# A change to a kernel

A Trainium2 kernel in raw Bass. Each change is traced through the code before it is run; then its result is given, and at the end why.

## The inputs

The reference program's inputs, by name, type and shape:

~~~text
L0_attn_x: float32 [4, 1024, 256]
L0_attn_qkv_w: float32 [256, 768]
L0_attn_qkv_b: float32 [768]
L0_attn_gate_w: float32 [256, 256]
L0_attn_gate_b: float32 [256]
L0_attn_ln_g: float32 [256]
L0_attn_ln_b: float32 [256]
L0_ffn_w_q: float32 [256, 512]
L0_ffn_w_k: float32 [256, 512]
L0_ffn_w_gate: float32 [256, 64]
L0_ffn_value_experts: float32 [8, 8, 256, 64]
L0_ffn_output_experts: float32 [8, 8, 64, 256]
L1_attn_Wq: float32 [256, 256]
L1_attn_bq: float32 [256]
L1_attn_Wk: float32 [256, 256]
L1_attn_bk: float32 [256]
L1_attn_Wv: float32 [256, 256]
L1_attn_bv: float32 [256]
L1_attn_Wo: float32 [256, 256]
L1_attn_bo: float32 [256]
L1_attn_dp_w1: float32 [256, 128]
L1_attn_dp_b1: float32 [128]
L1_attn_ln_g: float32 [128]
L1_attn_ln_b: float32 [128]
L1_attn_dp_w2: float32 [128, 1]
L1_attn_dp_b2: float32 [1]
L1_attn_g_w1: float32 [1, 16]
L1_attn_g_b1: float32 [16]
L1_attn_g_w2: float32 [16, 1]
L1_attn_g_b2: float32 [1]
L1_ffn_w1_w: float32 [1024, 256]
L1_ffn_w1_s: float32 [1024]
L1_ffn_w2_w: float32 [1024, 256]
L1_ffn_w2_s: float32 [1024]
L1_ffn_h1_w: float32 [1024, 1024]
L1_ffn_h1_s: float32 [1024]
L1_ffn_h2_w: float32 [1024, 1024]
L1_ffn_h2_s: float32 [1024]
L1_ffn_w3_w: float32 [256, 1024]
L1_ffn_w3_s: float32 [256]
~~~

## The kernel

This version passes the check below. Parts that the changes do not touch are left out, as marked.

~~~python
from collections import namedtuple
from contextlib import ExitStack
import numpy as np
import concourse.bass as bass
from concourse import mybir
ALU = mybir.AluOpType
ACT = mybir.ActivationFunctionType
F32 = mybir.dt.float32
F32R = mybir.dt.float32r
BF16 = mybir.dt.bfloat16
AX_X = mybir.AxisListType.X
P = 128
D = 256
KC = D // P
SEQS = 4
T = 1024
NT = T // P
HALF = 512
# ... lines 19 to 27 left out
HID = 1024
HC = HID // P
class Memory:
    def __init__(self, nc, ctx):
        def sb(name, shape, dt=F32):
            return ctx.enter_context(nc.sbuf_tensor("sb_" + name, shape, dt))
        self.ps = ctx.enter_context(nc.psum_tensor("sums", [P, 8 * HALF], F32))
        self.x = sb("x", [P, NT, D])
        self.nx = sb("nx", [P, NT, D])
        self.stats, self.moments = sb("stats", [P, NT, 6]), sb("moments", [P, NT, 2])
# ... lines 38 to 40 left out
        self.weights_copy, self.weights_copied, self.weights_given = None, None, []
        self.misfit = sb("misfit", [P, 1])
# ... lines 43 to 46 left out
class Chain:
    def __init__(self, engine, sem):
        self.engine, self.sem, self.n = engine, sem, 0
    def __call__(self, instruction):
        self.n += 1
        instruction.then_inc(self.sem, 1)
        self.engine.wait_ge(self.sem, self.n)
# ... lines 54 to 58 left out
FETCH = " nx_in nx_stats nx_moments nx_sd nx_chain nx_ready"
# ... lines 60 to 66 left out
def fetch_load(sp, m, s, src):
    sp.dma_start(m.nx[:, :, :], src).then_inc(s.nx_in, 16)
def fetch_stats(dve, m, s):
    dve.wait_ge(s.nx_in, 16)
    for t in range(NT):
        last = dve.bn_stats(m.stats[:, t, :], m.nx[:, t, :])
    last.then_inc(s.nx_stats, 1)
    dve.wait_ge(s.nx_stats, 1)
    for t in range(NT):
        last = dve.bn_aggr(m.moments[:, t, :], m.stats[:, t, :])
    last.then_inc(s.nx_moments, 1)
def fetch_sd(act, m, s):
    act.wait_ge(s.nx_moments, 1)
    act.activation(m.sd[:, :], m.moments[:, :, 1], ACT.Sqrt, bias=m.eps[:, 0:1]).then_inc(s.nx_sd, 1)
# ... lines 81 to 83 left out
def fetch_scale(dve, m, s, t):
    dve.tensor_scalar(m.nx[:, t, :], m.nx[:, t, :], m.moments[:, t, 0:1], m.rstd[:, t:t + 1],
                      ALU.subtract, ALU.mult).then_inc(s.nx_ready, 1)
# ... lines 87 to 93 left out
        def _(sp):
            if src is not None:
                fetch_load(sp, m, s, src)
            load(sp)
        @block.tensor
        def _(pe):
            if by_tensor:
                by_tensor(pe)
        @block.vector
        def _(dve):
            if begin:
                begin(dve)
            if src is not None:
                fetch_stats(dve, m, s)
                fetch_norm(dve, m, s)
            if by_vector:
                by_vector(dve)
        @block.scalar
        def _(act):
            if src is not None:
                fetch_sd(act, m, s)
            if by_scalar:
                by_scalar(act)
        @block.gpsimd
        def _(pool):
            if by_pool:
                by_pool(pool)
    with nc.Block() as block:
        @block.gpsimd
        def _(pool):
            clear(pool, s)
        @block.sync
        def _(sp):
            copy_weights(sp, m)
def copy_weights(sp, m):
    at = 0
    for given in m.weights_given:
        _p, c, n = given.shape
        sp.dma_start(m.weights_copy[:, at:at + c * n], given.rearrange("p c n -> p (c n)")).then_inc(m.weights_copied, 16)
# ... lines 133 to 153 left out
def entry_residual(pool, m, s):
    pool.tensor_copy(m.x[:, :, :], m.nx[:, :, :]).then_inc(s.x_copied, 1)
# ... lines 156 to 162 left out
def layer1(nc, ctx, m, I, src, dst):
    sb = lambda name, shape, dt=F32: ctx.enter_context(nc.sbuf_tensor("l1_" + name, shape, dt))
# ... lines 165 to 186 left out
    def begin(dve):
        dve.memset(m.eps[:, :], EPS).then_inc(ld.made, 1)
        dve.memset(m.misfit[:, :], 0.0).then_inc(ld.made, 1)
# ... lines 190 to 200 left out
    with nc.Fori(0, SEQS) as b:
# ... lines 202 to 204 left out
            def _(pool):
                clear(pool, s2)
                for j in range(2 * NG):
                    n, c = divmod(j // 2, KC)
                    pool.wait_ge(s.exp_ready, j + 1)
                    out = (kT if j % 2 == 0 else qT)[:, c, n * HALF:(n + 1) * HALF]
                    pool.wait_ge(s.relu_ready, j + 1)
                    pool.tensor_tensor(out, out, neg[:, j, :], ALU.add).then_inc(s.qkT_ready, 1)
            @block.sync
            def _(sp):
                sp.dma_start(m.x[:, :, :], src[b]).then_inc(s.x_in, 16)
                sp.wait_ge(s.x_in, 16)
# ... lines 217 to 242 left out
            def _(act):
                entry_copy(act, m, s, xT, affine=(lng, lnb))
                for g in range(NG):
                    c = g % KC
                    act.wait_ge(s.gate_mm, g + 1)
                    act.activation(gate[:, g, :], bank(m.ps, 2 + g % 2), ACT.Tanh, scale=0.5,
                                   bias=hbgate[:, c:c + 1]).then_inc(s.gate_read, 1)
                    for j in (2 * g, 2 * g + 1):
                        act.wait_ge(s.min_ready, j + 1)
                        act.activation(neg[:, j, :], neg[:, j, :], ACT.Exp).then_inc(s.exp_ready, 1)
# ... lines 253 to 273 left out
        with nc.Block() as block:
            s = s2
            @block.gpsimd
            def _(pool):
                clear(pool, s1)
                for k in range(NT):
                    pool.wait_ge(s.score_copied, k + 1)
                    diag = AT[:, k, k * P:(k + 1) * P]
                    pool.affine_select(out=diag, in_=diag, compare_op=ALU.is_ge, fill=0.0, base=0, pattern=[[1, P]],
                                       channel_multiplier=-1).then_inc(s.masked, 1)
            @block.tensor
            def _(pe):
                for k in range(NT + 1):
                    if k < NT:
                        if k >= 2:
                            pe.wait_ge(s.score_copied, k - 1)
                        for lo, hi in halves(k * P, T):
                            for c in range(KC):
                                last = pe.matmul(bank(m.ps, 2 * (k % 2), lo, hi), kT[:, c, k * P:(k + 1) * P],
                                                 qT[:, c, lo:hi], start=(c == 0), stop=(c == KC - 1))
                        last.then_inc(s.score_mm, 1)
                    if k >= 1:
                        t = k - 1
                        pe.wait_ge(s.masked, t + 1)
                        if t >= 2:
                            pe.wait_ge(s.y_ready, t - 1)
                        for k2 in range(t + 1):
                            last = pe.matmul(bank(m.ps, 4 + t % 2, 0, D + 2), AT[:, k2, t * P:(t + 1) * P], v[:, k2, :],
                                             start=(k2 == 0), stop=(k2 == t))
                        last.then_inc(s.out_mm, 1)
            @block.scalar
            def _(act):
                for k in range(NT):
                    if k == 4:
                        fetch_sd(act, m, s)
                    act.wait_ge(s.score_mm, k + 1)
                    act.copy(AT[:, k, k * P:T], bank(m.ps, 2 * (k % 2), k * P, T)).then_inc(s.score_copied, 1)
            @block.vector
            def _(dve):
                fetch_stats(dve, m, s)
                for t in range(NT):
                    if t == 4:
                        fetch_norm(dve, m, s)
                    dve.wait_ge(s.out_mm, t + 1)
                    dve.tensor_scalar(den[:, t, 0:1], bank(m.ps, 4 + t % 2, D, D + 1), DEN_EPS, None, ALU.add).then_inc(s.den, 1)
                    dve.wait_ge(s.den, t + 1)
                    dve.reciprocal(den[:, t, 1:2], den[:, t, 0:1]).then_inc(s.rden, 1)
                    dve.wait_ge(s.rden, t + 1)
                    dve.scalar_tensor_tensor(y[:, t, :], bank(m.ps, 4 + t % 2, 0, D), den[:, t, 1:2], m.x[:, t, :],
                                             ALU.mult, ALU.add).then_inc(s.y_ready, 1)
            @block.sync
            def _(sp):
                fetch_load(sp, m, s, src[(b + 1) % SEQS])
                store(sp, s, y, dst[b])
    return ld, s0, s1, s2
ENTRY2 = "transposed xT_ready logits exp_in exp_out chain gm_ready"
# ... lines 330 to 337 stand in the diff
    sb = lambda name, shape, dt=F32: ctx.enter_context(nc.sbuf_tensor("l2_" + name, shape, dt))
    wq, wk, wg = sb("wq", [P, KC, H0 * DH0]), sb("wk", [P, KC, H0 * DH0]), sb("wg", [P, KC, H0 * NE])
# ... lines 340 to 349 left out
    RK, RT = 4, 4
# ... lines 351 to 358 left out
    quarters = lambda x: x.rearrange("p a (r n) -> p (a r) n", n=HALF)
    rhi, rlo = quarters(qst[:, 0:2, :]), quarters(qrow[:, 0:2, :])
# ... lines 361 to 366 stand in the diff
    vhi, vlo = by_row(kst[:, 2:4, :]), by_row(krow[:, 2:4, :])
    gates_hi = od[:, 1, 0:N].bitcast(F32R)
# ... lines 369 to 383 left out
    s3 = signals(nc, ctx, "l2_out", OUT2)
    s4 = signals(nc, ctx, "l2_entry", ENTRY2)
    sf = signals(nc, ctx, "l2_next", FETCH)
# ... lines 387 to 396 left out
    def entry_turn(pe, t):
        if t:
            pe.wait_ge(s4.xT_ready, t)
        for c in range(KC):
            last = pe.transpose(bank(m.ps, ENTRY, c * P, (c + 1) * P), m.nx[:, t, c * P:(c + 1) * P], m.ident[:, :])
        last.then_inc(s4.transposed, 1)
    def entry_take(act, t):
        act.wait_ge(s4.transposed, t + 1)
        act.copy(xT[:, :, t * P:(t + 1) * P], bank(m.ps, ENTRY, 0, D).rearrange("p (c q) -> p c q", c=KC)).then_inc(s4.xT_ready, 1)
# ... lines 406 to 415 left out
    def gate_steps(dve):
        step = Chain(dve, s4.chain)
# ... lines 418 to 423 left out
        return [clamped, lambda: None, raised,
                lambda: step(dve.reciprocal(g[:, :], z[:, :])),
                lambda: step(dve.tensor_reduce(top[:, :], by_head(g), AX_X, ALU.max)),
# ... lines 427 to 429 left out
                lambda: step(dve.tensor_reduce(win[:, :], by_head(first), AX_X, ALU.max)),
                lambda: step(dve.tensor_tensor(by_head(first), by_head(first), every(win), ALU.is_equal)),
                lambda: dve.tensor_tensor(gm[:, :], first[:, :], g[:, :], ALU.mult).then_inc(s4.gm_ready, 1)]
    def x_hi(act, t):
        cols = slice(t * P, (t + 1) * P)
        act.wait_ge(s4.xT_ready, t + 1)
        act.copy(xhi[:, :, cols], xT[:, :, cols]).then_inc(s1.x_hi, 1)
    def x_lo(dve, t):
        cols = slice(t * P, (t + 1) * P)
        dve.wait_ge(s1.x_hi, t + 1)
        dve.tensor_tensor(xlo[:, :, cols], xT[:, :, cols], xhi[:, :, cols].bitcast(F32), ALU.subtract).then_inc(s1.x_parts, 1)
    def first_value_hi(act):
        act.copy(vhi[:, 0, :, :], ve[:, 0, :, :]).then_inc(s1.ve_hi, 1)
    def first_value_lo(dve, c):
        if c == 0:
            dve.wait_ge(s1.ve_hi, 1)
        part = dve.tensor_tensor(vlo[:, 0, c, :], ve[:, 0, c, :], vhi[:, 0, c, :].bitcast(F32), ALU.subtract)
        if c == KC - 1:
            part.then_inc(s1.ve_lo, 1)
# ... lines 449 to 463 left out
    def by_scalar(act):
# ... lines 465 to 469 left out
        act.wait_ge(ld.weights, 16 * 7)
# ... lines 471 to 476 stand in the diff
                         pick[:, :].unsqueeze(2).to_broadcast([P, H0 * NE, DH0])).then_inc(ld.sel, 1)
    fetch_first(nc, m, s0, src[0], load, by_tensor=by_tensor, by_vector=by_vector, by_scalar=by_scalar, by_pool=by_pool)
    def warm(pe, at, times):
        for _ in range(times):
            pe.matmul(bank(m.ps, at), sel[:, 0, :], sel[:, 0:HALF // P, :], start=True, stop=True)
    def mask(pe, i):
        c, e, n = blocks[i]
        pe.matmul(bank(m.ps, mask_bank(i)), sel[:, c * NE + e, :], gmT[:, n * HALF:(n + 1) * HALF],
                  start=True, stop=True).then_inc(s3.mask_mm, 1)
    def route(dve, i):
        c, e, n = blocks[i]
        dve.wait_ge(s3.mask_mm, i + 1)
        if i >= RT:
            dve.wait_ge(s3.routed_lo, i - RT + 1)
        dve.tensor_tensor(routed[:, i % RT, :], oT[:, c, n * HALF:(n + 1) * HALF], bank(m.ps, mask_bank(i)),
                          ALU.mult).then_inc(s3.routed, 1)
    def route_hi(act, i):
        act.wait_ge(s3.routed, i + 1)
        if i >= RT:
            act.wait_ge(s3.out_mm, i - RT + 1)
        act.copy(rhi[:, i % RT, :], routed[:, i % RT, :]).then_inc(s3.routed_hi, 1)
    def route_lo(pool, i):
        pool.wait_ge(s3.routed_hi, i + 1)
        if i >= RT:
            pool.wait_ge(s3.out_mm, i - RT + 1)
        pool.tensor_tensor(rlo[:, i % RT, :], routed[:, i % RT, :], rhi[:, i % RT, :].bitcast(F32),
                           ALU.subtract).then_inc(s3.routed_lo, 1)
# ... lines 504 to 513 left out
    def hi_parts(act, c, j):
# ... lines 515 to 517 left out
        for odd in (0, 1):
            got, slot = bank(m.ps, PROJ, 0, HALF, half(odd)), (2 * c + odd) % RK
            if kind == "k":
                act.copy(kst[half(odd), slot, cols], got)
# ... lines 522 to 539 left out
    def values():
# ... lines 541 to 550 left out
        with nc.Block() as block:
            @block.sync
            def _(sp):
                for h in range(2, H0):
                    sp.wait_ge(s.ve_lo, h - 1)
                    sp.dma_start(ve[:, h % 2, :, :], I["ve2"][:, :, h]).then_inc((s.even_ve_in, s.odd_ve_in)[h % 2], 16)
# ... lines 557 to 587 left out
            def _(act):
                def expert_hi(h):
                    if h >= 2:
                        act.wait_ge((s.even_ve_in, s.odd_ve_in)[h % 2], 16 * (h // 2))
                        act.wait_ge(s.value_mm, NT * (h - 1))
                    act.copy(vhi[:, h % 2, :, :], ve[:, h % 2, :, :]).then_inc(s.ve_hi, 1)
                def take_gates(n):
                    act.wait_ge(s.gates_turned, n + 1)
                    act.copy(gmT[:, n * HALF:(n + 1) * HALF], bank(m.ps, PROJ)).then_inc(s.gmT_ready, 1)
                expert_hi(1)
                expert_hi(2)
                take_gates(0)
                take_gates(1)
                expert_hi(3)
                for j in range(4):
                    hi_parts(act, 0, j)
                    expert_hi(4 + j)
            @block.vector
            def _(dve):
                tiles = lambda x: x.rearrange("p (t n) -> p t n", t=NT)
                for n, (h, t) in enumerate(order):
                    dve.wait_ge(s.value_mm, n + 1)
                    if n >= VM:
                        k = n - VM
                        dve.wait_ge(s.pool_v_ready if pooled(k) else s.v_ready, pools_to(k) if pooled(k) else dves_to(k))
                    at = (t * H0 + h) * NE
                    dve.tensor_tensor(by_key(vm[:, n % VM, :]), by_key(bank(m.ps, n % RING)),
                                      gm[:, at:at + NE].unsqueeze(1).to_broadcast([P, DH0, NE]), ALU.mult).then_inc(s.value_masked, 1)
                    if not pooled(n):
                        dve.wait_ge(s.value_masked, n + 1)
                        dve.tensor_reduce(vx[:, t, h // 2, vin(h)], by_key(vm[:, n % VM, :]), AX_X, ALU.add).then_inc(s.v_ready, 1)
                    if n == HILO_AT:
# ... lines 620 to 622 left out
                        dve.tensor_tensor(hilo[:, :, 1, :], tiles(gm[:, :]), tiles(gates_hi.bitcast(F32)),
                                          ALU.subtract).then_inc(s.hilo_ready, 1)
# ... lines 625 to 627 left out
            def _(pool):
                clear(pool, s3)
                clear(pool, sf)
                step = Chain(pool, s.pool_chain)
                def expert_lo(h):
                    pool.wait_ge(s.ve_hi, h + 1)
                    pool.tensor_tensor(vlo[:, h % 2, :, :], ve[:, h % 2, :, :], vhi[:, h % 2, :, :].bitcast(F32),
                                       ALU.subtract).then_inc(s.ve_lo, 1)
                expert_lo(1)
                for n, (h, t) in enumerate(order):
# ... lines 638 to 642 left out
                    if pooled(n):
                        pool.wait_ge(s.value_masked, n + 1)
                        slot = by_key(vm[:, n % VM, :])
# ... lines 646 to 648 left out
    def attention(own, b):
        sb = lambda name, shape, dt=F32: own.enter_context(nc.sbuf_tensor("l2b_" + name, shape, dt))
        ROWS = DH0 + 1
        mx = sb("mx", [P, H0, NT], F32R)
        s = s2
        units = [(k, lo, hi) for k in range(NT) for lo, hi in halves(k * P, T)]
# ... lines 655 to 661 stand in the diff
        has = lambda h: 0 <= h < H0
        carried = (s.even_carried, s.odd_carried)
# ... lines 664 to 674 stand in the diff
        def max_bank(h, k):
            if h == 0:
                return PV if k % 2 else MAX
            return MAX + (k % 2 if k >= NT // 2 else 0)
# ... lines 679 to 685 stand in the diff
                    if h >= RK:
                        sp.wait_ge(s.score_mm, U * (h - RK + 1))
                    for k in range(NT):
                        t = NT - 1 - k
                        sp.wait_ge(s.max_read, NT * h + k + 1)
# ... lines 691 to 696 stand in the diff
                        if over >= 0 and k == ROW_BACK:
                            sp.wait_ge(s.den_turned, over + 1)
                            sp.dma_start(inverse[over, :].rearrange("(p k) -> p k", p=P), denp[:, over % 2, :]).then_inc(s.row_in, 16)
                        if over >= 0 and k == SPREAD:
                            sp.wait_ge(s.row_in, 16 * (over + 1))
                            if over >= 2:
                                sp.wait_ge(s.o_ready, over - 1)
                            sp.dma_start(rden[vcol(over), :], inverse[over:over + 1, :].to_broadcast([DH0, T])).then_inc(s.rden_in, 16)
                sp.wait_ge(s.oe_in, 16)
            @block.tensor
            def _(pe):
# ... lines 708 to 723 left out
                def scores(h, k):
                    for n, (kk, lo, hi) in enumerate(units, U * h):
                        if kk != k:
                            continue
                        if n % U == 0:
                            pe.wait_ge(s.qk_parts, 4 * (h // 2 + 1))
                            pe.wait_ge(carried[h % 2], carried_to(h))
                            pe.wait_ge(s.row_ready, 1)
# ... lines 732 to 747 left out
                for x in ticks:
                    h2, k2 = scored_in(x)
                    h1, k1 = peaked_in(x)
# ... lines 751 to 765 left out
            def _(act):
# ... lines 767 to 775 left out
                def head_out(h):
                    act.wait_ge(s.pv_mm, NT * (h + 1))
                    if h >= 2:
                        act.wait_ge(s.o_ready, h - 1)
                    act.copy(od[:, h % 2, :], bank(m.ps, PV, 0, T)).then_inc(s.o_read, 1)
                for x in ticks:
# ... lines 782 to 788 left out
                    if x in SPLIT_HI:
                        es = slice(SPLIT_HI[x] * EH, (SPLIT_HI[x] + 1) * EH)
                        act.wait_ge(s.oe_in, 16)
                        act.copy(ohi0[:, es, :], oe[:, es, :]).then_inc(s3.oe_hi, 1)
# ... lines 793 to 796 left out
            def _(dve):
                for x in ticks:
                    h1, k1 = peaked_in(x)
                    if has(h1):
                        t = NT - 1 - k1
                        dve.wait_ge(s.max_mm, NT * h1 + k1 + 1)
# ... lines 803 to 808 stand in the diff
                        dve.reciprocal(denp[:, over % 2, :], denp[:, over % 2, :]).then_inc(s.den_turned, 1)
                    if x in SPLIT_LO:
                        es = slice(SPLIT_LO[x] * EH, (SPLIT_LO[x] + 1) * EH)
                        dve.wait_ge(s3.oe_hi, SPLIT_LO[x] + 1)
                        dve.wait_ge(s.score_mm, U * (H0 - 2))
                        dve.tensor_tensor(olo0[:, es, :], oe[:, es, :], ohi0[:, es, :].bitcast(F32), ALU.subtract).then_inc(s3.oe_lo, 1)
                    if x in ROUTE_AT:
                        dve.wait_ge(s.o_ready, 2)
                        route(dve, ROUTE_AT[x])
            @block.gpsimd
            def _(pool):
# ... lines 820 to 826 stand in the diff
                for i in range(AHEAD):
                    route_lo(pool, i)
    def output_experts(own, b):
        sb = lambda name, shape, dt=F32: own.enter_context(nc.sbuf_tensor("l2c_" + name, shape, dt))
        ohi1 = krow[:, 0:2, :].rearrange("p a (e d) -> p (a e) d", d=D)
        olo1_first, olo1 = (x[:, RK - 1, :].rearrange("p (e d) -> p e d", d=D) for x in (kst, krow))
# ... lines 833 to 864 stand in the diff
                sp.wait_ge(s.oe_lo, 2)
                sp.dma_start(oe[:, :, :], I["oe2"][:, 1]).then_inc(oe_in[1], 16)
                sp.wait_ge(s.last_den_turned, 1)
                for h in (6, 7):
                    sp.dma_start(inverse[h, :].rearrange("(p k) -> p k", p=P), denp[:, h % 2, :]).then_inc(s.last_row_in, 16)
# ... lines 870 to 883 stand in the diff
                            sp.dma_start(ve[:, h, :, :], I["ve2"][:, :, h]).then_inc(s.ve_in, 16)
                for t in range(0, NT, 2):
                    sp.wait_ge(s.y_ready, t + 2)
                    sp.dma_start(dst[b][:, t:t + 2, :], m.x[:, t:t + 2, :]).then_inc(st.y_out, 16)
                sp.wait_ge(s.ve_in, 32)
            @block.gpsimd
            def _(pool):
                clear(pool, s2)
                clear(pool, st)
                for i in range(AHEAD, len(blocks)):
                    route_lo(pool, i)
            @block.scalar
            def _(act):
                def expert_hi(c, j):
                    es = slice(j * EH, (j + 1) * EH)
                    act.wait_ge(oe_in[c], 16)
                    if c >= 2:
                        act.wait_ge(s.out_mm, PER_C * (c - 1))
                    act.copy(ohi_of(c, es), oe[:, es, :]).then_inc(s.oe_hi, 1)
                for i in range(AHEAD, len(blocks)):
                    if i in split_at:
                        expert_hi(*split_at[i])
                    route_hi(act, i)
                    if i == SD_AT:
                        fetch_sd(act, m, sf)
                    if i in turn_at:
                        entry_take(act, turn_at[i])
                    if i in x_hi_at:
                        x_hi(act, x_hi_at[i])
                    if i == EXP_AT:
                        gate_exp(act)
# ... lines 915 to 926 stand in the diff
                def expert_lo(c, j):
                    es = slice(j * EH, (j + 1) * EH)
                    dve.wait_ge(s.oe_hi, 2 * c + j + 1)
                    if c == 2:
                        dve.wait_ge(s.out_mm, PER_C)
                    dve.tensor_tensor(olo_of(c, es), oe[:, es, :], ohi_of(c, es).bitcast(F32), ALU.subtract).then_inc(s.oe_lo, 1)
                for i in range(AHEAD, len(blocks)):
                    if i - 2 in split_at:
                        expert_lo(*split_at[i - 2])
                    if blocks[i] == (H0 // 2 - 1, 0, 0):
                        dve.wait_ge(s.last_o_ready, len(last_o_at))
                    route(dve, i)
# ... lines 939 to 946 stand in the diff
                        fetch_scale(dve, m, sf, i - NORM_FROM - 1)
                    if i in x_lo_at:
                        x_lo(dve, x_lo_at[i])
                    if i in last_o_at:
                        h, n = last_o_at[i]
# ... lines 952 to 954 left out
                                          ALU.mult).then_inc(s.last_o_ready, 1)
                    if 0 <= i - GATES_FROM < len(gates):
# ... lines 957 to 976 stand in the diff
            @block.tensor
            def _(pe):
                for i in range(AHEAD, len(blocks) + AHEAD):
# ... lines 980 to 986 left out
                    pe.wait_ge(s.oe_lo, 2 * c + e // EH + 1)
                    pe.wait_ge(s.routed_lo, k + 1)
                    for j in range(HALF // P):
                        t, cols = n * (HALF // P) + j, slice(j * P, (j + 1) * P)
                        for r, w in ((rhi, ohi_of), (rhi, olo_of), (rlo, ohi_of)):
                            last = pe.matmul(m.ps[:, t * D:(t + 1) * D], r[:, k % RT, cols], w(c, expert(e))[:, 0, :],
# ... lines 993 to 995 left out
                    if i in turn_at:
                        pe.wait_ge(sf.nx_ready, turn_at[i] + 1)
                        entry_turn(pe, turn_at[i])
                    if i == LOGITS_AT:
                        gate_logits(pe)
    with nc.Fori(0, SEQS) as b:
# ... lines 1002 to 1006 left out
    with nc.Block() as block:
# ... lines 1008 to 1013 stand in the diff
ATTN3 = "max_mm max_read combined even_shifted odd_shifted score_mm exp_ready pv_mm o_read"
OUT3 = "bias_added turned rden o_ready turned_back oT_ready out_mm y_ready y_out"
def layer3(nc, ctx, m, I, src, dst):
    sb = lambda name, shape, dt=F32: ctx.enter_context(nc.sbuf_tensor("l3_" + name, shape, dt))
# ... lines 1018 to 1039 left out
    s3 = signals(nc, ctx, "l3_out", OUT3)
    sf = signals(nc, ctx, "l3_next", FETCH)
    with ExitStack() as own:
# ... lines 1043 to 1055 left out
        def by_scalar(act):
            act.wait_ge(ld.weights, 16 * 16)
            act.copy(select[:, :, :, :, :].rearrange("p a b r n -> p (a b r n)"), given[:, :]).then_inc(ld.select, 1)
            act.copy(rowpick[:, :, :], given_pick[:, :, :]).then_inc(ld.select, 1)
            act.copy(rowmask_qk[:, :, :], given_mask[:, 0, :, :]).then_inc(ld.select, 1)
            act.copy(rowmask_kq[:, :, :], given_mask[:, 1, :, :]).then_inc(ld.select, 1)
        fetch_first(nc, m, s0, None, load, by_scalar=by_scalar, by_pool=by_pool)
    def projections(own):
        sb = lambda name, shape, dt=F32: own.enter_context(nc.sbuf_tensor("l3a_" + name, shape, dt))
# ... lines 1065 to 1085 left out
        with nc.Block() as block:
# ... lines 1087 to 1131 left out
            def _(act):
# ... lines 1133 to 1146 left out
                for i in range(len(items)):
                    if i + 2 < len(items):
                        split(i + 2)
                    for j in (2 * i, 2 * i + 1):
                        if not by_vector(j):
# ... lines 1152 to 1155 left out
                            else:
                                act.copy(to, got).then_inc(s.act_stacked, 1)
# ... lines 1158 to 1167 left out
            def _(pool):
                clear(pool, s3)
                clear(pool, sf)
                entry_residual(pool, m, s)
                for i in range(len(items)):
                    pool.wait_ge(s.z_ready, i + 1)
                    pool.tensor_tensor(zlo[:, i % RZ, :], z[:, i % RZ, :], zhi[:, i % RZ, :].bitcast(F32),
                                       ALU.subtract).then_inc(s.lo_ready, 1)
            @block.vector
            def _(dve):
# ... lines 1178 to 1201 left out
                for t in range(NT):
                    dve.bn_aggr(mom[:, t, :], st[:, t, :]).then_inc(s.var_ready, 1)
# ... lines 1204 to 1220 left out
                dve.tensor_reduce(drift[:, :], g[:, :, :], AX_X, ALU.add).then_inc(s.gate_in, 1)
# ... lines 1222 to 1229 left out
    def attention(own, oraw, b):
        sb = lambda name, shape, dt=F32: own.enter_context(nc.sbuf_tensor("l3b_" + name, shape, dt))
        s = s2
        TPH = HALF // P
        LAG, AHEAD, RB, WARM, CARRIES, RP = 2, 4, 5, 2, 8, 4
# ... lines 1235 to 1272 left out
        with nc.Block() as block:
            @block.sync
            def _(sp):
                for u, (p, n) in enumerate(subs):
                    if u >= 2:
                        sp.wait_ge(shifted[u % 2], carried(u - 2))
                    for j in range(TPH):
                        if n:
                            sp.wait_ge(s.combined, combined_to(u, j))
                        else:
                            sp.wait_ge(s.max_read, last_tile(u) - TPH + j + 2)
                        at = n * HALF + j * P
                        for a in range(2):
                            sp.dma_start(qst[R * a + R // 2:R * a + R // 2 + 1, p, at:at + P].bitcast(F32),
                                         peak[:, u % RP, a, j:j + 1].bitcast(F32)).then_inc(shifted[u % 2], 16)
                fetch_load(sp, m, sf, src[(b + 1) % SEQS])
            @block.tensor
            def _(pe):
# ... lines 1291 to 1304 left out
                def scores_part(i, j, a):
# ... lines 1306 to 1308 left out
                    part = 4 * i + 2 * j + a
                    if part >= SCORE:
                        pe.wait_ge(s.exp_ready, part - SCORE + 1)
# ... lines 1312 to 1363 left out
            def _(act):
                def out(c):
                    g, n = chunks[c]
                    act.wait_ge(s.pv_mm, steps.index((c, keys[n][-1])) + 1)
                    act.copy(oraw[:, g, n * HALF:(n + 1) * HALF], bank(m.ps, PV)).then_inc(s.o_read, 1)
                for i, (c, k) in enumerate(steps):
                    if i - LAG - 1 in finish_in:
                        out(finish_in[i - LAG - 1])
                    lo, hi = span(c, k)
                    for j in range(2):
                        for a in range(2):
                            part = 4 * i + 2 * j + a
                            act.wait_ge(s.score_mm, part + 1)
                            if i >= RB:
                                act.wait_ge(s.pv_mm, i - RB + 1)
                            act.activation(prob[:, i % RB, j, a, 0:hi - lo], bank(m.ps, part % SCORE, 0, hi - lo), ACT.Exp,
                                           scale=SCALE1).then_inc(s.exp_ready, 1)
                out(len(chunks) - 1)
            @block.vector
            def _(dve):
                for i, (u, t, lo, hi) in enumerate(tiles):
                    p, n = subs[u]
                    out = (peak[:, u % RP] if n == 0 else (low if lo == 0 else high)[:, u % 2])[:, :, t % TPH]
                    if n == 0 and u >= RP:
                        dve.wait_ge(shifted[u % 2], carried(u - RP))
                    dve.wait_ge(s.max_mm, i + 1)
                    dve.reduce_max(out, max_pair(i)[:, :, 0:hi - lo], AX_X).then_inc(s.max_read, 1)
                    joined = slice(0, TPH - 1) if t % TPH == TPH - 2 else slice(TPH - 1, TPH)
                    if n and hi == (t + 1) * P and t % TPH >= TPH - 2:
                        dve.wait_ge(s.max_read, i + 1)
                        if u >= RP:
                            dve.wait_ge(shifted[u % 2], carried(u - RP))
                        dve.tensor_tensor(peak[:, u % RP, :, joined], low[:, u % 2, :, joined], high[:, u % 2, :, joined],
                                          ALU.max).then_inc(s.combined, 1)
                fetch_stats(dve, m, sf)
            @block.gpsimd
            def _(pool):
                clear(pool, s1)
    def output(own, oraw, b):
        sb = lambda name, shape, dt=F32: own.enter_context(nc.sbuf_tensor("l3c_" + name, shape, dt))
# ... lines 1404 to 1408 left out
        with nc.Block() as block:
            @block.tensor
            def _(pe):
                for step in range(NT + 2):
                    if step < NT:
                        t = step
                        if t >= 2:
                            pe.wait_ge(s.o_ready, t - 1)
# ... lines 1417 to 1419 left out
                    if 1 <= step <= NT:
                        t = step - 1
                        pe.wait_ge(s.o_ready, t + 1)
# ... lines 1423 to 1437 left out
            def _(act):
                fetch_sd(act, m, sf)
                for t in range(NT):
                    act.wait_ge(s.turned_back, t + 1)
                    if t >= 2:
                        act.wait_ge(s.out_mm, t - 1)
                    act.copy(oT[:, t % 2, :, :], bank(m.ps, 2 + t % 2, 0, D).rearrange("p (c q) -> p c q", c=KC)).then_inc(s.oT_ready, 1)
            @block.vector
            def _(dve):
                dve.tensor_tensor(m.x[:, :, :], m.x[:, :, :], bo[:, :].unsqueeze(1).to_broadcast([P, NT, D]), ALU.add).then_inc(s.bias_added, 1)
                for step in range(NT + 2):
                    if step < NT:
# ... lines 1450 to 1456 left out
                        dve.tensor_tensor(o[:, t % 2, :].rearrange("p (h k) -> p h k", h=H1), heads[:, :, 0:DH1],
                                          rden[:, t % 2, :].unsqueeze(2).to_broadcast([P, H1, DH1]), ALU.mult).then_inc(s.o_ready, 1)
# ... lines 1459 to 1468 left out
            def _(pool):
                clear(pool, s2)
            @block.sync
            def _(sp):
                store(sp, s, y, dst[b])
# ... lines 1474 to 1487 left out
WEIGHTS4 = [("w14", KC, HID), ("w24", KC, HID), ("h14", HC, HID), ("h24", HC, HID), ("w34", HC, D)]
def layer4(nc, ctx, m, I, src, dst):
    sb = lambda name, shape, dt=F32: ctx.enter_context(nc.sbuf_tensor("l4_" + name, shape, dt))
    weights = [sb(name, [P, c, n], F32R) for name, c, n in WEIGHTS4]
    w1, w2, h1, h2, w3 = weights
    scale = sb("scale", [P, 4, HC])
    s3v = sb("s3", [P, D])
# ... lines 1495 to 1498 left out
    RT, RB, OUTS = 3, 6, HALF // P
# ... lines 1500 to 1508 left out
    nx_in, y_out = (s.even_nx_in, s.odd_nx_in), (s.even_y_out, s.odd_y_out)
# ... lines 1510 to 1521 left out
    with nc.Block() as block:
        @block.tensor
        def _(pe):
# ... lines 1525 to 1541 left out
            misfit = pe.value_load(flag[0:1, 0:1])
# ... lines 1543 to 1724 left out
        def _(pool):
            def residual(n):
                pool.wait_ge(s.nx_ready, OUTS * (n + 1))
                if n >= 2:
                    pool.wait_ge(y_out[n % 2], 16 * 2 * (n // 2))
                pool.tensor_copy(m.x[:, half_tiles(n), :], m.nx[:, half_tiles(n), :]).then_inc(s.x_copied, 1)
            residual(0)
            for n in range(UNITS):
                for o in range(HC):
                    k = chunk(n, 0, o)
                    pool.wait_ge(s.hi_ready, k + 1)
                    pool.tensor_tensor(ulo[:, slot(n, 0), o, :], made[:, k % RT, :], uhi[:, slot(n, 0), o, :].bitcast(F32),
                                       ALU.subtract).then_inc(s.h0_ready, 1)
                if n + 1 < UNITS:
                    residual(n + 1)
# ... lines 1740 to 1770 left out
def program(nc, I, layers, src, between, out):
    with ExitStack() as ctx:
        sb = lambda name, shape, dt=F32: ctx.enter_context(nc.sbuf_tensor("sb_" + name, shape, dt))
        m = Memory(nc, ctx)
        m.weights_copied = ctx.enter_context(nc.semaphore("weights_copied"))
        m.weights_copy = nc.dram_tensor("weights_copy", (P, sum(c * n for _name, c, n in WEIGHTS4)), F32, kind="Internal").ap()
# ... lines 1777 to 1784 left out
                    def _(pool):
                        for stage in used:
                            clear(pool, stage)
# ... lines 1788 to 1820 left out
def layout3(i):
    out = np.arange(P)
    copy = out % (4 * DH1) // DH1
# ... lines 1824 to 1832 left out
    for part in range(2):
# ... lines 1834 to 1860 left out
    I = {name: nc.dram_tensor(name, a.shape, mybir.dt.from_np(a.dtype), kind="ExternalInput").ap() for name, a in arrays.items()}
# ... lines 1862 to 1866 left out
~~~

## The check

Each version is built for the chip and then run in the instruction-level simulator with its race detector on. The run must end, and the outputs must be finite and agree with the reference within bounds. A version can fail by a data race, a semaphore race, a deadlock, NaN or inf, wrong values, a read of memory that it has not written, or a refusal by the build. The simulator fills memory that was never written with NaN and refuses most reads of bytes that still belong to an earlier tile.

## Change 1, to the kernel above

~~~diff
--- before.py
+++ after.py
@@ -330,8 +330,8 @@
 VALUES2 = ("x_copied x_hi x_parts even_ve_in odd_ve_in ve_hi ve_lo value_mm value_masked v_ready pool_chain pool_v_ready "
            "gates_hi hilo_ready gates_turned gmT_ready")
 ATTN2 = ("qk_mm qk_hi qk_parts max_mm max_read row_ready even_carried odd_carried score_mm exp_ready pv_mm o_read "
-         "den_in den_turned row_in rden_in o_ready oe_in")
-OUT2 = ("even_weight_in odd_weight_in weight_rounded weight_compared weight_checked worst ve_in oe_in1 oe_in2 oe_in3 oe_hi oe_lo "
+         "den_in den_turned row_in rden_in o_ready oe_in even_weight_in odd_weight_in weight_chain weight_unlike weight_taken")
+OUT2 = ("ve_in oe_in1 oe_in2 oe_in3 oe_hi oe_lo "
         "mask_mm routed routed_hi routed_lo out_mm y_ready last_den_in last_den_turned last_row_in last_rden_in last_o_ready")
 CLAMP = 80.0
 def layer2(nc, ctx, m, I, src, dst):
@@ -361,6 +361,12 @@
     VM = 6
     vm = sb("vm", [P, VM, HALF])
     routed = vm[:, 0:RT, :]
+    CHECKS = 8
+    W = m.weights_copy.shape[1] // (SEQS * CHECKS)
+    scratch = vm[:, :, :].rearrange("p a n -> p (a n)")
+    word = scratch[:, 0:2 * W].rearrange("p (a n) -> p a n", a=2)
+    rounded, unlike = scratch[:, 2 * W:3 * W].bitcast(F32R), scratch[:, 3 * W:4 * W]
+    worst = sb("worst", [P, W])
     prob = m.nx[:, :, :].rearrange("p (a t) d -> p a (t d)", a=2)
     xhi, xlo = qst[:, 2:4, :], qrow[:, 2:4, :]
     by_row = lambda x: x.rearrange("p a (c n) -> p a c n", c=KC)
@@ -471,6 +477,7 @@
         first_value_hi(act)
     def by_pool(pool):
         pool.memset(denp[:, :, :], 1.0).then_inc(st.y_out, STORED)
+        pool.memset(worst[:, :], 0.0)
         pool.memset(vx[:, :, :, :], 1.0).then_inc(ld.ones, 1)
         pool.wait_ge(ld.weights, 16 * 7)
         pool.tensor_copy(sel[:, :, :].rearrange("p n (a k) -> p (n a) k", a=2),
@@ -655,7 +662,7 @@
         U = len(units)
         through = lambda k: sum(kk <= k for kk, _lo, _hi in units)
         WAIT = 2
-        APART = 2
+        PROJECT_FROM, APART = 1, 2
         ticks = range(NT, NT * (H0 + 2) + WAIT + 1)
         scored_in = lambda x: divmod(x - 2 * NT - WAIT, NT)
         peaked_in = lambda x: divmod(x - NT, NT)
@@ -664,11 +671,11 @@
         carried_to = lambda h: 16 * NT * (h // 2 + 1)
         DIVIDED = H0 - 2
         divided_in = lambda x: divmod(x - 3 * NT, NT)
-        ROW_OUT, TURNED, ROW_BACK, SPREAD = 3, 5, 5, 7
+        ROW_OUT, TURNED, ROW_BACK, SPREAD, CHUNK_AT = 3, 5, 5, 7, 1
         SPLIT_HI, SPLIT_LO = {60: 0, 62: 1}, {73: 0, 74: 1}
         MASK_AT, ROUTE_AT, ROUTE_HI_AT = {78: 0, 79: 1, 80: 2}, {79: 0, 80: 1, 81: 2}, {80: 0, 81: 1, 82: 2}
         def project_in(x):
-            c, ahead = divmod(x - WAIT, 2 * NT)
+            c, ahead = divmod(x - PROJECT_FROM, 2 * NT)
             if 1 <= c < H0 // 2 and ahead in range(0, 4 * APART, APART):
                 return c, ahead // APART
         MAX, PV = 3, 5
@@ -679,7 +686,14 @@
         with nc.Block() as block:
             @block.sync
             def _(sp):
+                weight_in = (s.even_weight_in, s.odd_weight_in)
+                def weight_chunk(j):
+                    sp.dma_start(word[:, j % 2, :],
+                                 m.weights_copy.rearrange("p (b j n) -> b j p n", b=SEQS, n=W)[b, j]).then_inc(weight_in[j % 2], 16)
                 sp.dma_start(oe[:, :, :], I["oe2"][:, 0]).then_inc(s.oe_in, 16)
+                sp.wait_ge(m.weights_copied, 16 * len(WEIGHTS4))
+                for j in range(2):
+                    weight_chunk(j)
                 for h in range(H0):
                     if h >= 2:
                         sp.wait_ge(carried[h % 2], carried_to(h - 2))
@@ -691,6 +705,9 @@
                         sp.dma_start(qrow[DH0:ROWS, h % RK, t * P:(t + 1) * P].bitcast(F32),
                                      mx[:, h, t:t + 1].bitcast(F32)).then_inc(carried[h % 2], 16)
                         over = h - 2
+                        if 1 <= h <= CHECKS - 2 and k == CHUNK_AT:
+                            sp.wait_ge(s.weight_unlike, h)
+                            weight_chunk(h + 1)
                         if over >= 0 and k == ROW_OUT:
                             sp.wait_ge(s.o_read, over + 1)
                             sp.dma_start(denp[:, over % 2, :], den_row(over)).then_inc(s.den_in, 16)
@@ -803,6 +820,9 @@
                         dve.reduce_max(mx[:, h1, t:t + 1], bank(m.ps, max_bank(h1, k1), 0, (t + 1) * P), AX_X).then_inc(s.max_read, 1)
                     if project_in(x):
                         lo_parts(dve, *project_in(x))
+                    if k1 == NT - 2 and h1 >= 1:
+                        dve.wait_ge(s.weight_unlike, h1)
+                        dve.scalar_tensor_tensor(worst[:, :], unlike, 0.0, worst[:, :], ALU.not_equal, ALU.max).then_inc(s.weight_taken, 1)
                     over, k = divided_in(x)
                     if 0 <= over < DIVIDED and k == TURNED:
                         dve.wait_ge(s.den_in, 16 * (over + 1))
@@ -820,7 +840,21 @@
                 clear(pool, s1)
                 clear(pool, s4)
                 pool.memset(krow[DH0:ROWS, :, :].bitcast(F32), -1.0).then_inc(s.row_ready, 1)
+                step = Chain(pool, s.weight_chain)
+                def check_weights(j):
+                    pool.wait_ge((s.even_weight_in, s.odd_weight_in)[j % 2], 16 * (j // 2 + 1))
+                    step(pool.tensor_copy(rounded, word[:, j % 2, :]))
+                    if j:
+                        pool.wait_ge(s.weight_taken, j)
+                    pool.tensor_tensor(unlike, word[:, j % 2, :], rounded.bitcast(F32), ALU.subtract).then_inc(s.weight_unlike, 1)
+                pool.wait_ge(s.row_ready, 1)
+                check_weights(0)
+                check_weights(1)
                 for h in range(DIVIDED):
+                    if h:
+                        pool.wait_ge(s.o_ready, h)
+                    check_weights(h + 2)
+                    pool.wait_ge(s.weight_unlike, h + 3)
                     pool.wait_ge(s.rden_in, 16 * (h + 1))
                     pool.tensor_tensor(oT[vcol(h), h // 2, :], od[vcol(h), h % 2, :], rden[vcol(h), :], ALU.mult).then_inc(s.o_ready, 1)
                 pool.wait_ge(s.o_ready, DIVIDED)
@@ -833,32 +867,21 @@
         ohi_of = lambda c, es: (ohi1 if c % 2 else ohi0)[:, es, :]
         olo_of = lambda c, es: olo0[:, es, :] if c % 2 == 0 else olo1_first[:, es, :] if es.start < EH else olo1[:, es.start - EH:es.stop - EH, :]
         expert = lambda e: slice(e, e + 1)
-        turn_at = {11 + 3 * t: t for t in range(NT)}
-        x_hi_at = {12 + 3 * t: t for t in range(NT)}
-        x_lo_at = {13 + 3 * t: t for t in range(NT)}
-        LOGITS_AT, GATES_FROM, EXP_AT, STATS_AT, SD_AT, NORM_FROM = 35, 37, 38, 5, 6, 7
-        LAST_TURNED, last_o_at = 4, {24: (6, 0), 27: (6, 1), 30: (7, 0), 33: (7, 1)}
-        VALUE_HI_AT, value_lo_at = 48, {49: 0, 51: 1}
+        turn_at = {13 + 3 * t: t for t in range(NT)}
+        x_hi_at = {14 + 3 * t: t for t in range(NT)}
+        x_lo_at = {15 + 3 * t: t for t in range(NT)}
+        LOGITS_AT, GATES_FROM, EXP_AT, MOMENTS_AT, SD_AT, NORM_FROM = 37, 39, 40, 8, 8, 9
+        stats_at = {4: 0, 5: 1, 6: 2, 7: 3}
+        LAST_TURNED, last_o_at = 4, {23: (6, 0), 26: (6, 1), 29: (7, 0), 32: (7, 1)}
+        VALUE_HI_AT, value_lo_at = 51, {53: 0, 55: 1}
         PER_C = NE * NH
         oe_in = (None, s3.oe_in1, s3.oe_in2, s3.oe_in3)
-        split_at = {4: (1, 0), 8: (1, 1)}
+        split_at = {9: (1, 0), 13: (1, 1)}
         split_at.update({(c - 1) * PER_C + 4 + 4 * j: (c, j) for c in range(2, H0 // 2) for j in range(2)})
-        CHECKS = 16
-        W = m.weights_copy.shape[1] // (SEQS * CHECKS)
-        word = vm[:, RT:VM, 0:W]
-        rounded = sb("rounded", [P, 2, W], F32R)
-        worst = sb("worst", [P, CHECKS + 1])
-        check_at = {8 + 3 * j: j for j in range(CHECKS)}
-        weight_in = (s3.even_weight_in, s3.odd_weight_in)
         s = s3
         with nc.Block() as block:
             @block.sync
             def _(sp):
-                def weight_chunk(j):
-                    if j >= 2:
-                        sp.wait_ge(s.weight_checked, j - 1)
-                    sp.dma_start(word[:, j % 2, :],
-                                 m.weights_copy.rearrange("p (b j n) -> b j p n", b=SEQS, n=W)[b, j]).then_inc(weight_in[j % 2], 16)
                 for h in (6, 7):
                     sp.dma_start(denp[:, h % 2, :], den_row(h)).then_inc(s.last_den_in, 16)
                 fetch_load(sp, m, sf, src[b + 1])
@@ -870,14 +893,9 @@
                 sp.wait_ge(s.last_row_in, 32)
                 for h in (6, 7):
                     sp.dma_start(rden[vcol(h), :], inverse[h:h + 1, :].to_broadcast([DH0, T])).then_inc(s.last_rden_in, 16)
-                sp.wait_ge(m.weights_copied, 16 * len(WEIGHTS4))
-                for j in range(4):
-                    weight_chunk(j)
                 for c in range(2, H0 // 2):
                     sp.wait_ge(s.oe_lo, 2 * c)
                     sp.dma_start(oe[:, :, :], I["oe2"][:, c]).then_inc(oe_in[c], 16)
-                    for j in range(6 * c - 8, 6 * c - 2):
-                        weight_chunk(j)
                     if c == 2:
                         sp.wait_ge(s.last_o_ready, len(last_o_at))
                         for h in range(2):
@@ -915,12 +933,6 @@
                     if i == VALUE_HI_AT:
                         act.wait_ge(s.ve_in, 32)
                         first_value_hi(act)
-                    if i in check_at:
-                        j = check_at[i]
-                        act.wait_ge(weight_in[j % 2], 16 * (j // 2 + 1))
-                        if j >= 2:
-                            act.wait_ge(s.weight_compared, j - 1)
-                        act.copy(rounded[:, j % 2, :], word[:, j % 2, :]).then_inc(s.weight_rounded, 1)
             @block.vector
             def _(dve):
                 gates = gate_steps(dve)
@@ -939,8 +951,18 @@
                     if i == LAST_TURNED:
                         dve.wait_ge(s.last_den_in, 32)
                         dve.reciprocal(denp[:, :, :], denp[:, :, :]).then_inc(s.last_den_turned, 1)
-                    if i == STATS_AT:
-                        fetch_stats(dve, m, sf)
+                    if i in stats_at:
+                        part = stats_at[i]
+                        if part == 0:
+                            dve.wait_ge(sf.nx_in, 16)
+                        for t in range(2 * part, 2 * part + 2):
+                            stat = dve.bn_stats(m.stats[:, t, :], m.nx[:, t, :])
+                        stat.then_inc(sf.nx_stats, 1)
+                    if i == MOMENTS_AT:
+                        dve.wait_ge(sf.nx_stats, len(stats_at))
+                        for t in range(NT):
+                            moment = dve.bn_aggr(m.moments[:, t, :], m.stats[:, t, :])
+                        moment.then_inc(sf.nx_moments, 1)
                     if i == NORM_FROM:
                         fetch_rstd(dve, m, sf)
                     if NORM_FROM < i <= NORM_FROM + NT:
@@ -957,20 +979,6 @@
                         gates[i - GATES_FROM]()
                     if i in value_lo_at:
                         first_value_lo(dve, value_lo_at[i])
-                    if i - 1 in check_at:
-                        j = check_at[i - 1]
-                        dve.wait_ge(s.weight_rounded, j + 1)
-                        dve.wait_ge(weight_in[j % 2], 16 * (j // 2 + 1))
-                        dve.tensor_tensor(word[:, j % 2, :], word[:, j % 2, :], rounded[:, j % 2, :].bitcast(F32),
-                                          ALU.not_equal).then_inc(s.weight_compared, 1)
-                    if i - 2 in check_at:
-                        j = check_at[i - 2]
-                        dve.wait_ge(s.weight_compared, j + 1)
-                        dve.reduce_max(worst[:, j:j + 1], word[:, j % 2, :], AX_X).then_inc(s.weight_checked, 1)
-                dve.wait_ge(s.weight_checked, CHECKS)
-                dve.reduce_max(worst[:, CHECKS:], worst[:, 0:CHECKS], AX_X).then_inc(s.worst, 1)
-                dve.wait_ge(s.worst, 1)
-                dve.tensor_tensor(m.misfit[:, :], m.misfit[:, :], worst[:, CHECKS:], ALU.max).then_inc(s.worst, 1)
                 for t in range(NT):
                     dve.wait_ge(s.out_mm, len(blocks) - (t < NT // 2))
                     dve.tensor_tensor(m.x[:, t, :], m.x[:, t, :], m.ps[:, t * D:(t + 1) * D], ALU.add).then_inc(s.y_ready, 1)
@@ -1008,6 +1016,9 @@
         @block.sync
         def _(sp):
             sp.wait_ge(st.y_out, STORED)
+        @block.vector
+        def _(dve):
+            dve.reduce_max(m.misfit[:, :], worst[:, :], AX_X)
     return ld, s0, s1, s2, s3, s4, sf, st
 PROJ3 = ("transposed xT_ready x_copied qk_mm z_ready lo_ready stack_mm act_stacked dve_stacked h_mm v_mm v_read chain var_ready sd_ready hn_ready gelu_ready drift_ready "
          "g_ready g_gelu gate_in gate_ready vx_ready")
~~~

### Trace

1. The diff in order.
   - Signals: `weight_*` names leave OUT2; five new ones join ATTN2 (`s2`).
   - Layer scope: `scratch` views of `vm`, a lasting `worst` [P, W], CHECKS 8.
   - `by_pool`: `worst` is zeroed.
   - `project_in`: offset 1 instead of WAIT = 2.
   - Attention: SP loads chunks, Pool rounds and subtracts, DVE folds into `worst`.
   - Output: tick tables move, statistics are split in four, the old checking goes.
   - Last block: `m.misfit` comes from `worst`.

2. Shapes. WEIGHTS4 gives 2048 + 2048 + 8192 + 8192 + 2048 = 22528 columns. W = 22528 / 32 = 704, so 4 sequences of 8 chunks cover every column. `word` is columns 0:1408, `rounded` 1408:2112, `unlike` 2112:2816, of 6 * 512 = 3072 in `vm`. `worst` takes 2816 bytes; the old `rounded` and `worst` took 2816 + 68 in the output scope. The new one lives beside the attention scope too, whose only printed tile is `mx` (256 bytes). The total cannot be formed; the growth is small.

3. Who fills `worst` first? `pool.memset(worst[:, :], 0.0)` stands in the entry block, ahead of the loop. Its first reader is DVE in a later block. The memset carries no increment, so the order is that of the block ends. Those ends already have to order the old code's last misfit write, whose increment nobody awaited. No uninitialised read appears.

4. Chunk reuse. Chunks 0 and 1 are loaded at once, into slots 0 and 1. For h = 1..6, SP at k = 1 does `sp.wait_ge(s.weight_unlike, h)` and loads chunk h + 1. At h = 1, chunk 2 goes to slot 0 after check 0 has finished its subtraction; at h = 6, chunk 7 goes to slot 1 after check 5. Each parity has one DMA in flight, and Pool waits 16 * (j // 2 + 1): 16 for chunks 0 and 1, 64 for 6 and 7. The Trainium skill warns about two in-flight DMAs sharing a semaphore; here chunk j + 2 is issued only after Pool awaited chunk j, so the partial counts cannot mix.

5. Pool and DVE on `unlike` and `worst`. Check j waits `weight_taken` j before overwriting `unlike`. DVE's take needs k1 = 6 and h1 >= 1, hence x = 14 + 8*h1: 22, 30, ..., 70, 78. Ticks end at 82, so there are eight takes. The one at x = 78 has h1 = 8 and lies outside `has(h1)`, so it still runs and waits `weight_unlike` 8. Could one take read `worst` before the previous write lands? Take 2 waits `weight_unlike` 2, which Pool raises only after `weight_taken` 1, an increment on the completed first take. The chain closes it.

6. Pool against itself. The copy into `rounded` goes through Chain, so the subtraction reads finished data. Does check 1's copy overwrite `rounded` while check 0's subtraction still reads it? No wait stands between them. Both cover the same partitions, and the Trainium skill states that each Q7 core starts the next Pool instruction after finishing its own share, with only other cores' partitions exposed. Each core overwrites only what it has already read. The instructions on other partition ranges, `krow[DH0:ROWS]` and `vcol(h)`, are fenced by `row_ready`, `o_ready` and `weight_unlike` waits.

7. A cycle? Pool's loop h runs check h + 2, which needs chunk h + 2 (SP at head h + 1, k = 1) and `weight_taken` h + 2 (DVE x = 30 + 8h). It then waits for `rden`, sent by SP at head h + 2, k = 7, after DVE x = 31 + 8h. So the check needs nothing later than `rden` already did. SP at head h, k = 1 has seen `max_read` 8h + 2, so DVE is past x = 8h + 9, beyond the take at 8h + 6 that check h - 1 needs. Trip h = 2: check 1 needs take 1, x = 22, before SP's position at x = 25. Last: take 8 at x = 78 needs check 7 in Pool loop 5, which needs take 7 (x = 70), chunk 7 (SP head 6) and `o_ready` 5 (head 4's `rden`, SP head 6, k = 7). All precede it; no cycle.

8. `routed` overlaps `word` and `rounded`: slots 0..2 are columns 0:1536. `route` runs at x = 79, 80, 81, after DVE's own wait for `weight_unlike` 8 at x = 78, so all Pool reads and all chunk DMAs are over. `routed` ends at 2048, below `unlike` at 2112.

9. `project_in`: c = 1 at x = 17, 19, 21, 23; c = 2 at 33, 35, 37, 39. Heads 2 and 4 are peaked from x = 24 and 40, so the parts come in time. Slots 0 and 1 are rewritten for c = 2 from x = 33, when head 1's last score group (k2 = 7) is due in the same tick. Does a wait guard `kst`? Lines 515 to 517 and 522 to 539 are left out. Prior exps belong to earlier ticks, so a wait on `score_mm` 24 there would not by itself close a cycle. The printed lines show no fault.

10. Output statistics. Four increments at i = 4..7 make `nx_stats` 4; i = 8 waits `len(stats_at)` = 4, then `nx_moments` rises. ACT's `fetch_sd` after `route_hi` 8 needs only DVE's i = 8. `fetch_rstd` is at i = 9, scales at 10..17, turns at 13..34, each later than its scale. Logits 37, gates from 39, exp 40 keep their spacing.

11. Splits at 9 and 13 give `oe_lo` 4 by i = 15; the c = 2 load follows, used at i = (c-1)*PER_C + 4 after `oe_lo` 4. `last_o_at` ends at 32, before the c = 3 load that SP issues behind `last_o_ready`. `first_value_hi` writes `kst[:, 2]`, while `olo1_first` sits in `kst[:, 3]`. No overlap.

12. Operands: Pool reads and writes SBUF only, and already writes F32R elsewhere. `scalar_tensor_tensor` has two SBUF inputs both starting at partition 0. Difference not equal to zero is the same test as before. The final `reduce_max` runs after the loop, ahead of layer 4's read.

13. Every followed suspicion closes. The riskiest new access is `route` writing over `word` and `rounded`, closed by `dve.wait_ge(s.weight_unlike, h1)` at x = 78. What remains is the unprinted guard of the earlier projection. A pass is forecast.

Verdict before the run: it passes the check (chance of passing: 80 in 100).

### Result

The version failed with a data race.

~~~text
RaceCondition: Single-core race (core 0)
WRITE(l2_vm) without proper synchronization with prior op READ(l2_vm) which is Pool instruction #152, but this WRITE is only synchronized with Pool instructions through #151.
Prior Instruction I-3726 :  PL TensorTensor wait:S[l2_attn_weight_chain]>=1 out=[dt.float32@l2_vm_set+2112:[[3072, 128], [1, 704]]] in=[dt.float32@l2_vm_set:[[3072, 128], [1, 704]], dt.float32@l2_vm_set+1408:[[3072, 128], [1, 704]]] op=AluOpType.subtract  update:S[l2_attn_weight_unlike]++1
Current Instruction I-3728 :  PL TensorCopy wait:S[l2_attn_odd_weight_in]>=16 out=[dt.float32r@l2_vm_set+1408:[[3072, 128], [1, 704]]] in=[dt.float32@l2_vm_set+704:[[3072, 128], [1, 704]]]  update:S[l2_attn_weight_chain]++1
~~~

## Trying a fix

Step 6 found this pair and wrongly dismissed it: #152 is check 0's subtraction I-3726, and I-3728 is check 1's copy, both at +1408. The chain reaches only #151. Check 2's copy repeats the slip, so `check_weights` itself must wait for `weight_unlike` j.

~~~diff
--- before.py
+++ after.py
@@ -844,4 +844,6 @@
                 def check_weights(j):
                     pool.wait_ge((s.even_weight_in, s.odd_weight_in)[j % 2], 16 * (j // 2 + 1))
+                    if j:
+                        pool.wait_ge(s.weight_unlike, j)
                     step(pool.tensor_copy(rounded, word[:, j % 2, :]))
                     if j:
~~~

Subtraction j - 1 raises `weight_unlike` to j on completion, so every later copy into `rounded` now follows its last read. That subtraction needs only `weight_taken` j - 1, already awaited by Pool, so no cycle is added and no count or space changes. The main remaining risk is a fault hidden behind this one: the earlier projection at x = 33 relies on left-out guards, and the build of the final reduction is untested. Chance of passing: 77 in 100.

The patched version passed the check.

The pass confirms that the awaited `weight_unlike` gives the order that the check asks for. By the code and the pages a chip's result did not need that wait; the patched version was not run on a chip. Check 0's subtraction can no longer overlap check 1's copy. From check 3 on, `h + 3` already gave that order. The forecast's "needs only `weight_taken`" is false: the subtraction also needs its chunk and `step(pool.tensor_copy(...))`. Pool has awaited these too by then, so no cycle is added all the same. Nor was the build untested: the first run had passed it. The risk that it named at the left-out guards was a guess.

## Why change 1 failed

The rule is that Pool's queue order, by the message, does not count: semaphore waits or an explicit drain must order the overwrite after an earlier read, directly or through other instructions. Before the change, `rounded` had two slots, and ACT waited `weight_compared` j - 1 before reusing one.

For a chip, the GPSIMD page has each core start the next instruction after its own share. Both operands start at the same partition, so each core overwrites only what it has read.

On a chip. Only the checker objects to this; by the code and the pages no harm to the result on a chip follows (not run).

The trace in hindsight. Step 6 reached the exact pair, stated "No wait stands between them", and closed it with "Each core overwrites only what it has already read." That argues about the chip; the check includes a race detector, and the step assumed that the detector credits Pool's program order.

The printed code gave a hint. Pool waits for its own copy through `Chain`, although the subtraction that follows covers the same partitions. It also waits for its own memset with `pool.wait_ge(s.row_ready, 1)` and for its own subtraction with `h + 3` in the loop, but these two waits stand between instructions on different partition ranges. Comparing the calls with the `h + 3` wait shows two overwrites of `rounded` without it: check 1 after check 0, and check 2, in the loop's first trip, after check 1.

Step 6 missed the second pair, and step 13's "Every followed suspicion closes" fell with it. The chunk counts in step 4 and the tick and cycle counts in steps 5 and 7 hold, and the patched version leaves them as they were.

To carry over. When a helper that reuses one scratch tile is called several times in a row on Pool, check that semaphore waits or an explicit drain order each overwrite after the last reader, a wait by its own increment or by a later one that follows from it, since this race detector does not accept Pool's program order even on identical partitions.
